# DLRM forward pass as a raw five-engine kernel: bottom MLP, embedding gather, pairwise dots, split-precision top MLP, with manual semaphores and scoped SBUF reuse

A Trainium2 kernel in raw Bass, reviewed for correctness before it was run.

## The reference

~~~python
import numpy as np
import jax
import jax.numpy as jnp
def _softmax(x, axis=-1):
    return jax.nn.softmax(x, axis=axis)
def _gelu(x):
    return jax.nn.gelu(x, approximate=True)
def _silu(x):
    return jax.nn.silu(x)
def _sigmoid(x):
    return jax.nn.sigmoid(x)
def _layernorm(x, axis=-1, eps=1e-05):
    m = jnp.mean(x, axis=axis, keepdims=True)
    v = jnp.var(x, axis=axis, keepdims=True)
    return (x - m) / jnp.sqrt(v + eps)
def _scatter_add(tgt, idx, src, axis=0):
    return tgt.at[idx].add(src)
def _segment_sum(src, seg, n):
    return jax.ops.segment_sum(src, seg, n)
kernel_name = 'mk_rec_standalone_d1_rec_r8_645f4d'
def setup_inputs(seed: int=0):
    np.random.seed(seed)
    _w = jnp.asarray
    def _rec_inputs():
        import jax
        import jax.numpy as jnp
        _rk = jax.random.key(seed)
        r_dense_x = 8.7408e-05 + 1.0001 * jax.random.normal(jax.random.fold_in(_rk, 1), (512, 13), jnp.float32)
        r_sparse_x = jnp.stack([jax.random.randint(jax.random.fold_in(jax.random.fold_in(_rk, 2), 0), (512,), 0, 49999, jnp.int32), jax.random.randint(jax.random.fold_in(jax.random.fold_in(_rk, 2), 1), (512,), 0, 6250, jnp.int32), jax.random.randint(jax.random.fold_in(jax.random.fold_in(_rk, 2), 2), (512,), 0, 6250, jnp.int32), jax.random.randint(jax.random.fold_in(jax.random.fold_in(_rk, 2), 3), (512,), 0, 49998, jnp.int32), jax.random.randint(jax.random.fold_in(jax.random.fold_in(_rk, 2), 4), (512,), 1, 49999, jnp.int32), jax.random.randint(jax.random.fold_in(jax.random.fold_in(_rk, 2), 5), (512,), 1, 6250, jnp.int32), jax.random.randint(jax.random.fold_in(jax.random.fold_in(_rk, 2), 6), (512,), 0, 49995, jnp.int32), jax.random.randint(jax.random.fold_in(jax.random.fold_in(_rk, 2), 7), (512,), 1, 6250, jnp.int32), jax.random.randint(jax.random.fold_in(jax.random.fold_in(_rk, 2), 8), (512,), 0, 6250, jnp.int32), jax.random.randint(jax.random.fold_in(jax.random.fold_in(_rk, 2), 9), (512,), 3, 49999, jnp.int32), jax.random.randint(jax.random.fold_in(jax.random.fold_in(_rk, 2), 10), (512,), 2, 49998, jnp.int32), jax.random.randint(jax.random.fold_in(jax.random.fold_in(_rk, 2), 11), (512,), 0, 49997, jnp.int32), jax.random.randint(jax.random.fold_in(jax.random.fold_in(_rk, 2), 12), (512,), 0, 6250, jnp.int32), jax.random.randint(jax.random.fold_in(jax.random.fold_in(_rk, 2), 13), (512,), 0, 49999, jnp.int32), jax.random.randint(jax.random.fold_in(jax.random.fold_in(_rk, 2), 14), (512,), 1, 49994, jnp.int32), jax.random.randint(jax.random.fold_in(jax.random.fold_in(_rk, 2), 15), (512,), 2, 6250, jnp.int32), jax.random.randint(jax.random.fold_in(jax.random.fold_in(_rk, 2), 16), (512,), 1, 6250, jnp.int32), jax.random.randint(jax.random.fold_in(jax.random.fold_in(_rk, 2), 17), (512,), 0, 6250, jnp.int32), jax.random.randint(jax.random.fold_in(jax.random.fold_in(_rk, 2), 18), (512,), 1, 6250, jnp.int32), jax.random.randint(jax.random.fold_in(jax.random.fold_in(_rk, 2), 19), (512,), 0, 49998, jnp.int32), jax.random.randint(jax.random.fold_in(jax.random.fold_in(_rk, 2), 20), (512,), 1, 6250, jnp.int32), jax.random.randint(jax.random.fold_in(jax.random.fold_in(_rk, 2), 21), (512,), 1, 49997, jnp.int32), jax.random.randint(jax.random.fold_in(jax.random.fold_in(_rk, 2), 22), (512,), 3, 49998, jnp.int32), jax.random.randint(jax.random.fold_in(jax.random.fold_in(_rk, 2), 23), (512,), 2, 6250, jnp.int32), jax.random.randint(jax.random.fold_in(jax.random.fold_in(_rk, 2), 24), (512,), 2, 6250, jnp.int32), jax.random.randint(jax.random.fold_in(jax.random.fold_in(_rk, 2), 25), (512,), 2, 49998, jnp.int32)], axis=1)
        return (r_dense_x, r_sparse_x)
    r_dense_x, r_sparse_x = _rec_inputs()
    def _L0_rec_setup():
        import jax, jax.numpy as jnp
        import numpy as np
        N_FEAT = 27
        LI = np.array([i for i in range(N_FEAT) for j in range(i)])
        LJ = np.array([j for i in range(N_FEAT) for j in range(i)])
        def _mlp(x, Ws, bs):
            for W, b in zip(Ws, bs):
                x = jax.nn.relu(x @ W + b)
            return x
        key = jax.random.key(seed)
        ks = jax.random.split(key, 32)
        B, V, D = (4096, 6250, 128)
        bot = [13, 512, 256, 128]
        top = [479, 1024, 1024, 512, 256, 1]
        inp = {'dense_x': jax.random.normal(ks[0], (B, 13), dtype=jnp.float32), 'sparse_x': jax.random.randint(ks[1], (B, 26), 0, V, dtype=jnp.int64), 'emb': jax.random.normal(ks[2], (26, V, D), dtype=jnp.float32) * 0.01}
        for i in range(3):
            inp[f'bw{i}'] = jax.random.normal(ks[3 + i], (bot[i], bot[i + 1]), dtype=jnp.float32) * (1.0 / np.sqrt(bot[i]))
            inp[f'bb{i}'] = jnp.zeros((bot[i + 1],), dtype=jnp.float32)
        for i in range(5):
            inp[f'tw{i}'] = jax.random.normal(ks[8 + i], (top[i], top[i + 1]), dtype=jnp.float32) * (1.0 / np.sqrt(top[i]))
            inp[f'tb{i}'] = jnp.zeros((top[i + 1],), dtype=jnp.float32)
        return inp
    _L0_rec_all = _L0_rec_setup()
    _L0_rec_in = {k: v for k, v in _L0_rec_all.items() if k in ('emb', 'bw0', 'bb0', 'bw1', 'bb1', 'bw2', 'bb2', 'tw0', 'tb0', 'tw1', 'tb1', 'tw2', 'tb2', 'tw3', 'tb3', 'tw4', 'tb4')}
    del _L0_rec_all
    return {'r_dense_x': r_dense_x, 'r_sparse_x': r_sparse_x, 'L0_rec_emb': _L0_rec_in['emb'], 'L0_rec_bw0': _L0_rec_in['bw0'], 'L0_rec_bb0': _L0_rec_in['bb0'], 'L0_rec_bw1': _L0_rec_in['bw1'], 'L0_rec_bb1': _L0_rec_in['bb1'], 'L0_rec_bw2': _L0_rec_in['bw2'], 'L0_rec_bb2': _L0_rec_in['bb2'], 'L0_rec_tw0': _L0_rec_in['tw0'], 'L0_rec_tb0': _L0_rec_in['tb0'], 'L0_rec_tw1': _L0_rec_in['tw1'], 'L0_rec_tb1': _L0_rec_in['tb1'], 'L0_rec_tw2': _L0_rec_in['tw2'], 'L0_rec_tb2': _L0_rec_in['tb2'], 'L0_rec_tw3': _L0_rec_in['tw3'], 'L0_rec_tb3': _L0_rec_in['tb3'], 'L0_rec_tw4': _L0_rec_in['tw4'], 'L0_rec_tb4': _L0_rec_in['tb4']}
def reference(r_dense_x, r_sparse_x, L0_rec_emb, L0_rec_bw0, L0_rec_bb0, L0_rec_bw1, L0_rec_bb1, L0_rec_bw2, L0_rec_bb2, L0_rec_tw0, L0_rec_tb0, L0_rec_tw1, L0_rec_tb1, L0_rec_tw2, L0_rec_tb2, L0_rec_tw3, L0_rec_tb3, L0_rec_tw4, L0_rec_tb4):
    import jax
    import jax.numpy as jnp
    def _L0_rec_ref(dense_x, sparse_x, emb, bw0, bb0, bw1, bb1, bw2, bb2, tw0, tb0, tw1, tb1, tw2, tb2, tw3, tb3, tw4, tb4):
        import jax, jax.numpy as jnp
        import numpy as np
        N_FEAT = 27
        LI = np.array([i for i in range(N_FEAT) for j in range(i)])
        LJ = np.array([j for i in range(N_FEAT) for j in range(i)])
        def _mlp(x, Ws, bs):
            for W, b in zip(Ws, bs):
                x = jax.nn.relu(x @ W + b)
            return x
        B = dense_x.shape[0]
        bot_out = _mlp(dense_x, [bw0, bw1, bw2], [bb0, bb1, bb2])
        gathered = jnp.take_along_axis(emb[None, :, :, :], sparse_x.T[None, :, :, None].astype(jnp.int32) * 0, 0) if False else jnp.stack([emb[t][sparse_x[:, t]] for t in range(emb.shape[0])], axis=1)
        features = jnp.concatenate([bot_out[:, None, :], gathered], axis=1)
        Z = jnp.einsum('bnd,bmd->bnm', features, features)
        interact = Z[:, LI, LJ]
        x = jnp.concatenate([bot_out, interact], axis=1)
        return _mlp(x, [tw0, tw1, tw2, tw3, tw4], [tb0, tb1, tb2, tb3, tb4])
    y = _L0_rec_ref(r_dense_x, r_sparse_x, L0_rec_emb, L0_rec_bw0, L0_rec_bb0, L0_rec_bw1, L0_rec_bb1, L0_rec_bw2, L0_rec_bb2, L0_rec_tw0, L0_rec_tb0, L0_rec_tw1, L0_rec_tb1, L0_rec_tw2, L0_rec_tb2, L0_rec_tw3, L0_rec_tb3, L0_rec_tw4, L0_rec_tb4)
    return y
_drawn_inputs = setup_inputs
def setup_inputs(seed=0):
    import zlib
    import numpy as np
    out = dict(_drawn_inputs(seed))
    spreads = {'L0_rec_bb0': (0.0, 0.282),
     'L0_rec_bb1': (0.0, 0.268),
     'L0_rec_bb2': (0.0, 0.1),
     'L0_rec_tb0': (0.0, 0.1),
     'L0_rec_tb1': (0.0, 0.1),
     'L0_rec_tb2': (0.0, 0.1),
     'L0_rec_tb3': (0.0, 0.1)}
    factors = {'L0_rec_emb': 4.327}
    for name, (base, spread) in spreads.items():
        noise = np.random.default_rng([zlib.crc32(name.encode()), seed]).standard_normal(out[name].shape)
        drawn = base * np.exp(spread * noise) if base else spread * noise
        out[name] = jnp.asarray(drawn.astype(out[name].dtype))
    for name, factor in factors.items():
        out[name] = (out[name] * factor).astype(out[name].dtype)
    return out
~~~

## The kernel

A first version; none has passed the check yet.

The kernel computes the whole recommendation model for 512 samples in four chunks of 128. It runs an fp32 bottom MLP, gathers 26 embedding rows per sample, forms all 351 pairwise dots and applies a five-layer top MLP. The weights of top layers 0 to 2 stay resident as float32r high and low halves, so each wide product takes three fast matmuls and keeps near-fp32 accuracy. SBUF space is recovered by scoping the bottom-MLP tensors and the weight staging ring, so that later working tensors reuse their bytes.

~~~python
from contextlib import ExitStack
import numpy as np
import concourse.bass as bass
from concourse import mybir
from concourse.alu_op_type import AluOpType as ALU
F32 = mybir.dt.float32
F32R = mybir.dt.float32r
I32 = mybir.dt.int32
U32 = mybir.dt.uint32
ACT = mybir.ActivationFunctionType
P = 128
BATCH, DENSE = 512, 13
CHUNKS = BATCH // P
TABLES, VOCAB, DIM = 26, 6250, 128
FEATS = TABLES + 1
SLOT = 32
LOT = 4
LOTS = -(-TABLES // LOT)
ACT_LOTS = (LOTS + 1) // 2
DVE_LOTS = LOTS // 2
GROUP = 4
BANK_GROUPS = 4
Z_BANKS = P // (GROUP * BANK_GROUPS)
HOPS = (FEATS - 1) // 2
PAIR_TILES = 3
PAIR_ROWS = FEATS * HOPS // PAIR_TILES
WRAP = FEATS + HOPS
BOT_TILE = PAIR_TILES
B0, B1, B2 = 512, 256, 128
T0, T1, T2, T3 = 1024, 1024, 512, 256
NB = 512
STAGES = 3
def pair_row_table():
    table = np.zeros((PAIR_ROWS, PAIR_TILES), np.uint32)
    for i in range(PAIR_TILES):
        for p in range(PAIR_ROWS):
            n = i * (FEATS // PAIR_TILES) + p // HOPS
            m = (n + p % HOPS + 1) % FEATS
            a, b = max(n, m), min(n, m)
            table[p, i] = DIM + a * (a - 1) // 2 + b
    return table
def flat(ap, offset, dims):
    return bass.AP(tensor=ap.tensor, offset=offset, ap=dims)
def after(eng, sem, count):
    if not isinstance(count, int) or count > 0:
        eng.wait_ge(sem, count)
def rec_kernel(nc, dense, sparse, emb, bw, bb, tw, tb, pair_rows, scratch, out):
    with ExitStack() as ctx:
        def sb(name, shape, dt=F32, scope=ctx):
            return scope.enter_context(nc.sbuf_tensor(name, shape, dt))
        def sem(name):
            return ctx.enter_context(nc.semaphore(name))
        w0h = sb("w0h", [P, PAIR_TILES + 1, T0], F32R)
        w0l = sb("w0l", [P, PAIR_TILES + 1, T0], F32R)
        w1h = sb("w1h", [P, T0 // P, T1], F32R)
        w1l = sb("w1l", [P, T0 // P, T1], F32R)
        w2h = sb("w2h", [P, T1 // P, T2], F32R)
        w2l = sb("w2l", [P, T1 // P, T2], F32R)
        w3 = sb("w3", [P, T2 // P, T3])
        w4 = sb("w4", [P, T3 // P])
        bias1 = sb("bias1", [P, T1])
        bias2 = sb("bias2", [P, T2])
        bias3 = sb("bias3", [P, T3 // P])
        bias4 = sb("bias4", [1, 1])
        ident = sb("ident", [P, P])
        botT = sb("botT", [P, BATCH])
        rows = sb("rows", [P, TABLES, DIM])
        featT = sb("featT", [P, P, SLOT])
        pairs = sb("pairs", [P, PAIR_TILES, P])
        out_row = sb("out_row", [1, BATCH])
        index_raw = sb("index_raw", [P, CHUNKS, TABLES], I32)
        index_tmp = sb("index_tmp", [P, CHUNKS, TABLES])
        index_base = sb("index_base", [P, CHUNKS, TABLES], I32)
        index = sb("index", [P, CHUNKS, TABLES], U32)
        pair_index = sb("pair_index", [PAIR_ROWS, PAIR_TILES], U32)
        with ExitStack() as early:
            x0 = sb("x0", [P, CHUNKS, DENSE], F32, early)
            x0T = sb("x0T", [DENSE, BATCH], F32, early)
            v0 = sb("v0", [DENSE, B0], F32, early)
            v1 = sb("v1", [P, B0 // P, B1], F32, early)
            v2 = sb("v2", [P, B1 // P, B2], F32, early)
            c0 = sb("c0", [P, B0 // P], F32, early)
            c1 = sb("c1", [P, B1 // P], F32, early)
            c2 = sb("c2", [P, 1], F32, early)
            h0T = sb("h0T", [P, B0 // P, BATCH], F32, early)
            h1T = sb("h1T", [P, B1 // P, BATCH], F32, early)
        dots = sb("dots", [FEATS, FEATS, P])
        y_evac = sb("y_evac", [P, 2, NB])
        y2T = sb("y2T", [P, T2 // P, P])
        y3T = sb("y3T", [P, T3 // P, P])
        with ExitStack() as early:
            stage = sb("stage", [P, STAGES, 1024], F32, early)
        xh = sb("xh", [P, PAIR_TILES + 1, P], F32R)
        xl = sb("xl", [P, PAIR_TILES + 1, P], F32R)
        yh = sb("yh", [P, 2, NB], F32R)
        yl = sb("yl", [P, 2, NB], F32R)
        def bank(name):
            return ctx.enter_context(nc.psum_tensor(name, [P, NB], F32))
        acc = [bank("acc0"), bank("acc1"), bank("acc2")]
        turned = [bank("turned0"), bank("turned1")]
        fz = [bank("fz0"), bank("fz1")]
        last = bank("last")
        s_sparse, s_dense, s_pidx, s_botw, s_topw, s_one = map(
            sem, ("sparse_in", "dense_in", "pair_index_in", "bottom_weights_in", "top_small_in", "ones_set"))
        s_base, s_ident0, s_ident, s_chain, s_index, s_pad = map(
            sem, ("index_base_set", "ident_zero", "ident_set", "index_chain", "index_ready", "pad_set"))
        s_stage = [sem(f"staged{i}") for i in range(STAGES)]
        s_wh, s_wl = sem("weight_hi"), sem("weight_lo")
        s_x0t, s_x0, s_l0b, s_h0, s_l1b, s_h1, s_l2b, s_bot = map(
            sem, ("x0_turned", "x0T_ready", "bot0_done", "h0_ready", "bot1_done", "h1_ready", "bot2_done",
                  "botT_ready"))
        s_gather = [sem(f"gathered{j}") for j in range(LOTS)]
        s_ft, s_fa, s_fd, s_fb = map(sem, ("lot_turned", "lot_copied_act", "lot_copied_dve", "bot_feature_copied"))
        s_z, s_za, s_zd = map(sem, ("dots_done", "dots_copied_act", "dots_copied_dve"))
        s_scr, s_pin = sem("scratch_written"), sem("pairs_in")
        s_xhb, s_xlb, s_xhp, s_xlp = map(sem, ("bot_hi", "bot_lo", "pairs_hi", "pairs_lo"))
        s_l = [sem(f"layer{i}_done") for i in range(5)]
        s_e = [sem(f"layer{i}_copied") for i in range(3)]
        s_t = [sem(f"layer{i}_turned") for i in range(3)]
        s_yh = [sem(f"layer{i}_hi") for i in range(2)]
        s_yl = [sem(f"layer{i}_lo") for i in range(2)]
        s_y2, s_y3, s_y4, s_out = map(sem, ("y2T_ready", "y3T_ready", "out_ready", "out_written"))
        def pair_piece(i):
            k = PAIR_ROWS + (i == PAIR_TILES - 1)
            return w0h[0:k, i, :], w0l[0:k, i, :], k
        pieces = [(w0h[:, BOT_TILE, :], w0l[:, BOT_TILE, :], P)]
        sources = [tw[0][0:P, :]]
        for k in range(T0 // P):
            pieces.append((w1h[:, k, :], w1l[:, k, :], P))
            sources.append(tw[1][k * P:(k + 1) * P, :])
        for k in range(0, T1 // P, 2):
            pieces.append((w2h[:, k:k + 2, :].rearrange("p k n -> p (k n)"),
                           w2l[:, k:k + 2, :].rearrange("p k n -> p (k n)"), P))
            sources.append(tw[2][k * P:(k + 2) * P, :].rearrange("(k p) n -> p k n", p=P))
        direct = len(pieces)
        pieces += [pair_piece(i) for i in range(PAIR_TILES)]
        total = len(pieces)
        def staged_count(n):
            return 16 * (n // STAGES + 1) + 16 * (n == total - 1)
        def dot_quadrant(z, s):
            at = z * GROUP * BANK_GROUPS + s
            to = dots[:, :, at:at + GROUP * (BANK_GROUPS - 1) + 1:GROUP].rearrange("n m g -> n g m")
            block_ = fz[z % 2][SLOT * s:SLOT * s + FEATS, 0:BANK_GROUPS * GROUP * FEATS]
            return to, block_.rearrange("n (g c) -> n g c", g=BANK_GROUPS)[:, :, s * FEATS:(s + 1) * FEATS]
        block = ctx.enter_context(nc.Block())
        @block.sync
        def _(sp):
            sp.dma_start(index_raw[:], sparse.rearrange("(c p) t -> p c t", p=P)).then_inc(s_sparse, 16)
            sp.dma_start(x0[:], dense.rearrange("(c p) d -> p c d", p=P)).then_inc(s_dense, 16)
            sp.dma_start(v0[:], bw[0]).then_inc(s_botw, 16)
            def load_piece(n):
                after(sp, s_wl, n - STAGES + 1)
                dst = stage[:, n % STAGES, :]
                if len(sources[n].shape) == 3:
                    dst = dst.rearrange("p (k n) -> p k n", k=2)
                sp.dma_start(dst, sources[n]).then_inc(s_stage[n % STAGES], 16)
            sp.dma_start(v1[:], bw[1].rearrange("(k p) n -> p k n", p=P)).then_inc(s_botw, 16)
            load_piece(0)
            sp.dma_start(v2[:], bw[2].rearrange("(k p) n -> p k n", p=P)).then_inc(s_botw, 16)
            load_piece(1)
            load_piece(2)
            sp.dma_start(pair_index[:], pair_rows).then_inc(s_pidx, 16)
            sp.dma_start(w3[:], tw[3].rearrange("(k p) n -> p k n", p=P)).then_inc(s_topw, 16)
            sp.dma_start(w4[:], tw[4].rearrange("(k p) n -> p (k n)", p=P), allow_slow_non_contiguous=True).then_inc(s_topw, 16)
            sp.dma_start(bias1[:], flat(tb[1], 0, [[0, P], [1, T1]])).then_inc(s_topw, 16)
            sp.dma_start(bias2[:], flat(tb[2], 0, [[0, P], [1, T2]])).then_inc(s_topw, 16)
            for n in range(STAGES, direct):
                load_piece(n)
            sp.wait_ge(s_wl, total - STAGES)
            sp.dma_start(stage[PAIR_ROWS:PAIR_ROWS + 1, (total - 1) % STAGES, :],
                         tb[0].rearrange("(o n) -> o n", o=1)).then_inc(s_stage[(total - 1) % STAGES], 16)
            def regroup(c):
                sp.wait_ge(s_za, Z_BANKS * (c + 1))
                sp.wait_ge(s_zd, Z_BANKS * (c + 1))
                after(sp, s_pin, 16 * PAIR_TILES * c)
                sp.dma_start(scratch[:, 0:FEATS, :], dots[:]).then_inc(s_scr, 16)
                sp.dma_start(scratch[:, FEATS:WRAP, :], dots[:, 0:HOPS, :]).then_inc(s_scr, 16)
                sp.wait_ge(s_scr, 32 * (c + 1))
                after(sp, s_xlp, c)
                if isinstance(c, int) and c == 0:
                    sp.wait_ge(s_one, 1)
                for i in range(PAIR_TILES):
                    tile_feats = FEATS // PAIR_TILES
                    src = flat(scratch, (i * tile_feats * (WRAP + 1) + 1) * P,
                               [[(WRAP + 1) * P, tile_feats], [P, HOPS], [1, P]])
                    sp.dma_start(pairs[0:PAIR_ROWS, i, :], src).then_inc(s_pin, 16)
            for c in range(CHUNKS):
                regroup(c)
            sp.wait_ge(s_y4, CHUNKS)
            sp.dma_start(out.rearrange("b o -> o b"), out_row[:]).then_inc(s_out, 16)
            sp.wait_ge(s_out, 16)
        @block.gpsimd
        def _(pool):
            pool.iota(index_base[:], pattern=[[0, CHUNKS], [VOCAB, TABLES]], base=0,
                      channel_multiplier=0).then_inc(s_base, 1)
            pool.memset(ident[:], 0.0).then_inc(s_ident0, 1)
            pool.wait_ge(s_ident0, 1)
            pool.affine_select(out=ident[:], in_=ident[:], compare_op=ALU.not_equal, fill=1.0, base=0,
                               pattern=[[-1, P]], channel_multiplier=1).then_inc(s_ident, 1)
            table = emb.rearrange("t v d -> (t v) d")
            def gather_chunk(c):
                for t in range(TABLES):
                    if t % LOT == 0:
                        after(pool, s_ft, LOTS * (c - 1) + t // LOT + 1)
                    pool.indirect_dma_start(
                        rows[:, t, :], None, table,
                        bass.IndirectOffsetOnAxis(ap=index[:, c, t:t + 1], axis=0)).then_inc(s_gather[t // LOT], 16)
            pool.wait_ge(s_index, 1)
            gather_chunk(0)
            pool.wait_ge(s_pidx, 16)
            for i in range(PAIR_TILES):
                n = direct + i
                pool.wait_ge(s_wl, n - STAGES + 1)
                pool.indirect_dma_start(
                    stage[0:PAIR_ROWS, n % STAGES, :], None, tw[0],
                    bass.IndirectOffsetOnAxis(ap=pair_index[:, i:i + 1], axis=0)).then_inc(s_stage[n % STAGES], 16)
            for c in range(1, CHUNKS):
                gather_chunk(c)
        @block.scalar
        def _(act):
            act.dma_start(c0[:], bb[0].rearrange("(k p) -> p k", p=P), allow_slow_non_contiguous=True).then_inc(s_botw, 16)
            act.dma_start(c1[:], bb[1].rearrange("(k p) -> p k", p=P), allow_slow_non_contiguous=True).then_inc(s_botw, 16)
            act.dma_start(c2[:], bb[2].rearrange("(k p) -> p k", p=P), allow_slow_non_contiguous=True).then_inc(s_botw, 16)
            act.dma_start(bias3[:], tb[3].rearrange("(k p) -> p k", p=P), allow_slow_non_contiguous=True).then_inc(s_topw, 16)
            act.dma_start(bias4[:], tb[4].rearrange("(o n) -> o n", o=1)).then_inc(s_topw, 16)
            def weight_hi(n):
                hi, _, k = pieces[n]
                act.wait_ge(s_stage[n % STAGES], staged_count(n))
                nc.scalar.copy(hi, stage[0:k, n % STAGES, :]).then_inc(s_wh, 1)
            def feature_lot(c, j):
                act.wait_ge(s_ft, LOTS * c + j + 1)
                w = min(LOT, TABLES - LOT * j)
                nc.scalar.copy(
                    featT[:, :, 1 + LOT * j:1 + LOT * j + w].rearrange("d b n -> d n b"),
                    fz[j % 2][:, 0:w * P].rearrange("d (n b) -> d n b", b=P)).then_inc(s_fa, 1)
            def dots_out(c):
                after(act, s_scr, 32 * c)
                for z in range(Z_BANKS):
                    act.wait_ge(s_z, Z_BANKS * c + z + 1)
                    for s in (0, 1):
                        ins = nc.scalar.copy(*dot_quadrant(z, s))
                    ins.then_inc(s_za, 1)
            def split_hi(layer, c, half):
                act.wait_ge(s_t[layer], 2 * c + half + 1)
                nc.scalar.activation(yh[:, half, :], turned[half][:], ACT.Relu).then_inc(s_yh[layer], 1)
            def bot_hi(c):
                after(act, s_l[0], 2 * c)
                nc.scalar.copy(xh[:, BOT_TILE, :], botT[:, c * P:(c + 1) * P]).then_inc(s_xhb, 1)
            def pairs_hi(c):
                act.wait_ge(s_pin, 16 * PAIR_TILES * (c + 1))
                after(act, s_l[0], 2 * c)
                nc.scalar.copy(xh[0:PAIR_ROWS + 1, 0:PAIR_TILES, :],
                               pairs[0:PAIR_ROWS + 1, :, :]).then_inc(s_xhp, 1)
            def layer2_out(c):
                act.wait_ge(s_t[2], c + 1)
                nc.scalar.activation(y2T[:].rearrange("p k b -> p (k b)"), turned[0][:],
                                     ACT.Relu).then_inc(s_y2, 1)
            def layer3_out(c):
                act.wait_ge(s_l[3], c + 1)
                for o in range(T3 // P):
                    ins = nc.scalar.activation(y3T[:, o, :], last[:, o * P:(o + 1) * P], ACT.Relu,
                                               bias=bias3[:, o:o + 1])
                ins.then_inc(s_y3, 1)
            def layer4_out(c):
                act.wait_ge(s_l[4], c + 1)
                nc.scalar.activation(out_row[0:1, c * P:(c + 1) * P], last[0:1, T3:T3 + P], ACT.Relu,
                                     bias=bias4[:]).then_inc(s_y4, 1)
            act.wait_ge(s_x0t, 1)
            nc.scalar.copy(x0T[:], turned[1][0:DENSE, :]).then_inc(s_x0, 1)
            act.wait_ge(s_botw, 6 * 16)
            for o in range(B0 // P):
                act.wait_ge(s_l0b, o + 1)
                nc.scalar.activation(h0T[:, o, :], (acc + [last])[o][:], ACT.Relu,
                                     bias=c0[:, o:o + 1]).then_inc(s_h0, 1)
            for o in range(B1 // P):
                act.wait_ge(s_l1b, o + 1)
                nc.scalar.activation(h1T[:, o, :], turned[o][:], ACT.Relu, bias=c1[:, o:o + 1]).then_inc(s_h1, 1)
            act.wait_ge(s_l2b, 1)
            nc.scalar.activation(botT[:], acc[0][:], ACT.Relu, bias=c2[:]).then_inc(s_bot, 1)
            act.wait_ge(s_pad, 1)
            lot = 0
            for n in range(direct):
                weight_hi(n)
                if n in (4, 7, 10):
                    feature_lot(0, lot)
                    lot += 2
            feature_lot(0, lot)
            act.wait_ge(s_topw, 6 * 16)
            def chunk(c):
                first = isinstance(c, int) and c == 0
                end = isinstance(c, int) and c == CHUNKS - 1
                if not first:
                    bot_hi(c)
                dots_out(c)
                if first:
                    for n in range(direct, total):
                        weight_hi(n)
                    act.wait_ge(s_wl, total)
                    bot_hi(c)
                else:
                    split_hi(1, c - 1, 1)
                    layer2_out(c - 1)
                pairs_hi(c)
                if not first:
                    layer3_out(c - 1)
                split_hi(0, c, 0)
                if not first:
                    layer4_out(c - 1)
                split_hi(0, c, 1)
                if not end:
                    for j in range(0, LOTS, 2):
                        feature_lot(c + 1, j)
                split_hi(1, c, 0)
            for c in range(CHUNKS):
                chunk(c)
            split_hi(1, CHUNKS - 1, 1)
            layer2_out(CHUNKS - 1)
            layer3_out(CHUNKS - 1)
            layer4_out(CHUNKS - 1)
        @block.vector
        def _(dve):
            nc.vector.memset(featT[:, :, FEATS:SLOT], 0.0).then_inc(s_pad, 1)
            nc.vector.memset(pairs[96:P, :, :], 1.0).then_inc(s_one, 1)
            dve.wait_ge(s_sparse, 16)
            nc.vector.tensor_scalar(index_tmp[:], index_raw[:], 0.0, float(VOCAB), ALU.is_lt,
                                    ALU.mult).then_inc(s_chain, 1)
            dve.wait_ge(s_chain, 1)
            nc.vector.tensor_tensor(index_tmp[:], index_tmp[:], index_raw[:], ALU.add).then_inc(s_chain, 1)
            dve.wait_ge(s_chain, 2)
            nc.vector.tensor_scalar(index_tmp[:], index_tmp[:], 0.0, float(VOCAB - 1), ALU.max,
                                    ALU.min).then_inc(s_chain, 1)
            dve.wait_ge(s_chain, 3)
            dve.wait_ge(s_base, 1)
            nc.vector.tensor_tensor(index[:], index_tmp[:], index_base[:], ALU.add).then_inc(s_index, 1)
            def weight_lo(n):
                hi, lo, k = pieces[n]
                dve.wait_ge(s_wh, n + 1)
                nc.vector.tensor_tensor(lo, stage[0:k, n % STAGES, :], hi.bitcast(F32),
                                        ALU.subtract).then_inc(s_wl, 1)
            def feature_lot(c, j):
                dve.wait_ge(s_ft, LOTS * c + j + 1)
                nc.vector.tensor_copy(
                    featT[:, :, 1 + LOT * j:1 + LOT * (j + 1)].rearrange("d b n -> d n b"),
                    fz[j % 2][:].rearrange("d (n b) -> d n b", b=P)).then_inc(s_fd, 1)
            def bot_feature(c):
                dve.wait_ge(s_ft, LOTS * c + 1)
                nc.vector.tensor_copy(featT[:, :, 0], botT[:, c * P:(c + 1) * P]).then_inc(s_fb, 1)
            def dots_out(c):
                after(dve, s_scr, 32 * c)
                for z in range(Z_BANKS):
                    dve.wait_ge(s_z, Z_BANKS * c + z + 1)
                    for s in (2, 3):
                        ins = nc.vector.tensor_copy(*dot_quadrant(z, s))
                    ins.then_inc(s_zd, 1)
            def bot_lo(c):
                dve.wait_ge(s_xhb, c + 1)
                nc.vector.tensor_tensor(xl[:, BOT_TILE, :], botT[:, c * P:(c + 1) * P],
                                        xh[:, BOT_TILE, :].bitcast(F32), ALU.subtract).then_inc(s_xlb, 1)
            def pairs_lo(c):
                dve.wait_ge(s_xhp, c + 1)
                nc.vector.tensor_tensor(xl[0:PAIR_ROWS + 1, 0:PAIR_TILES, :], pairs[0:PAIR_ROWS + 1, :, :],
                                        xh[0:PAIR_ROWS + 1, 0:PAIR_TILES, :].bitcast(F32),
                                        ALU.subtract).then_inc(s_xlp, 1)
            def copy_out(layer, c, half):
                if layer == 2:
                    dve.wait_ge(s_l[2], c + 1)
                    nc.vector.tensor_tensor(y_evac[:, 0, :], acc[2][:], bias2[:], ALU.add).then_inc(s_e[2], 1)
                    return
                dve.wait_ge(s_l[layer], 2 * c + half + 1)
                if layer == 0:
                    ins = nc.vector.tensor_copy(y_evac[:, half, :], acc[half][:])
                else:
                    ins = nc.vector.tensor_tensor(y_evac[:, half, :], acc[half][:],
                                                  bias1[:, half * NB:(half + 1) * NB], ALU.add)
                ins.then_inc(s_e[layer], 1)
            def split_lo(layer, c, half):
                dve.wait_ge(s_yh[layer], 2 * c + half + 1)
                nc.vector.scalar_tensor_tensor(out=yl[:, half, :], in0=turned[half][:], scalar=0.0,
                                               in1=yh[:, half, :].bitcast(F32), op0=ALU.max,
                                               op1=ALU.subtract).then_inc(s_yl[layer], 1)
            lot = 1
            for n in range(direct):
                weight_lo(n)
                if n in (5, 8, 11):
                    feature_lot(0, lot)
                    lot += 2
                if n == 2:
                    dve.wait_ge(s_bot, 1)
            bot_feature(0)
            dve.wait_ge(s_topw, 6 * 16)
            def chunk(c):
                first = isinstance(c, int) and c == 0
                end = isinstance(c, int) and c == CHUNKS - 1
                if not first:
                    bot_lo(c)
                dots_out(c)
                if first:
                    for n in range(direct, total):
                        weight_lo(n)
                    bot_lo(c)
                else:
                    split_lo(1, c - 1, 1)
                    copy_out(2, c - 1, 0)
                pairs_lo(c)
                for half in range(2):
                    copy_out(0, c, half)
                    split_lo(0, c, half)
                if not end:
                    for j in range(1, LOTS, 2):
                        feature_lot(c + 1, j)
                    bot_feature(c + 1)
                copy_out(1, c, 0)
                split_lo(1, c, 0)
                copy_out(1, c, 1)
            for c in range(CHUNKS):
                chunk(c)
            split_lo(1, CHUNKS - 1, 1)
            copy_out(2, CHUNKS - 1, 0)
        @block.tensor
        def _(pe):
            def turn_lot(c, j):
                w = min(LOT, TABLES - LOT * j)
                pe.wait_ge(s_gather[j], 16 * w * (c + 1))
                if j < 2:
                    after(pe, s_za, Z_BANKS * c)
                    after(pe, s_zd, Z_BANKS * c)
                elif j % 2 == 0:
                    pe.wait_ge(s_fa, ACT_LOTS * c + j // 2)
                else:
                    pe.wait_ge(s_fd, DVE_LOTS * c + j // 2)
                for i in range(w):
                    ins = nc.tensor.transpose(fz[j % 2][:, i * P:(i + 1) * P], rows[:, LOT * j + i, :], ident[:])
                ins.then_inc(s_ft, 1)
            def dots_of(c):
                pe.wait_ge(s_fa, ACT_LOTS * (c + 1))
                pe.wait_ge(s_fd, DVE_LOTS * (c + 1))
                pe.wait_ge(s_fb, c + 1)
                for z in range(Z_BANKS):
                    if z >= 2:
                        pe.wait_ge(s_za, Z_BANKS * c + z - 1)
                        pe.wait_ge(s_zd, Z_BANKS * c + z - 1)
                    for g in range(BANK_GROUPS):
                        b = (z * BANK_GROUPS + g) * GROUP
                        w = GROUP * FEATS
                        ins = nc.tensor.matmul(
                            fz[z % 2][:, g * w:(g + 1) * w].rearrange("n (s m) -> n s m", s=GROUP),
                            featT[:, b:b + GROUP, :].rearrange("d s n -> d (s n)"),
                            featT[:, b:b + GROUP, 0:FEATS], start=True, stop=True)
                    ins.then_inc(s_z, 1)
            def product(dst, ah, al, wh, wl, first, end):
                nc.tensor.matmul(dst, ah, wh, start=first, stop=False)
                nc.tensor.matmul(dst, ah, wl, start=False, stop=False)
                return nc.tensor.matmul(dst, al, wh, start=False, stop=end)
            def layer0(c, half, k, first=False, end=False):
                n = P if k == BOT_TILE else PAIR_ROWS + (k == PAIR_TILES - 1)
                cols = slice(half * NB, (half + 1) * NB)
                ins = product(acc[half][:], xh[0:n, k, :], xl[0:n, k, :], w0h[0:n, k, cols], w0l[0:n, k, cols],
                              first, end)
                if end:
                    ins.then_inc(s_l[0], 1)
            def upper(layer, half, k):
                wh, wl, dst = (w1h, w1l, acc[half]) if layer == 1 else (w2h, w2l, acc[2])
                cols = slice(half * NB, (half + 1) * NB)
                src, at = k // 4, slice((k % 4) * P, (k % 4 + 1) * P)
                ins = product(dst[:], yh[:, src, at], yl[:, src, at], wh[:, k, cols], wl[:, k, cols],
                              k == 0, k == T0 // P - 1)
                if k == T0 // P - 1:
                    ins.then_inc(s_l[layer], 1)
            def turn(layer, c, half):
                pe.wait_ge(s_e[layer], c + 1 if layer == 2 else 2 * c + half + 1)
                if layer == 0 and half == 0:
                    after(pe, s_y2, c)
                for i in range(NB // P):
                    ins = nc.tensor.transpose(turned[half][:, i * P:(i + 1) * P],
                                              y_evac[:, half, i * P:(i + 1) * P], ident[:])
                ins.then_inc(s_t[layer], 1)
            def split_ready(layer, c, half):
                pe.wait_ge(s_yh[layer], 2 * c + half + 1)
                pe.wait_ge(s_yl[layer], 2 * c + half + 1)
            def layer2(c):
                split_ready(1, c, 0)
                upper(2, 0, 0)
                turn(1, c, 1)
                for k in range(1, 4):
                    upper(2, 0, k)
                split_ready(1, c, 1)
                for k in range(4, 8):
                    upper(2, 0, k)
            def layer3(c):
                pe.wait_ge(s_y2, c + 1)
                after(pe, s_y4, c)
                for o in range(T3 // P):
                    for k in range(T2 // P):
                        ins = nc.tensor.matmul(last[:, o * P:(o + 1) * P], w3[:, k, o * P:(o + 1) * P],
                                               y2T[:, k, :], start=(k == 0), stop=(k == T2 // P - 1))
                ins.then_inc(s_l[3], 1)
            def layer4(c):
                pe.wait_ge(s_y3, c + 1)
                for k in range(T3 // P):
                    ins = nc.tensor.matmul(last[0:1, T3:T3 + P], w4[:, k:k + 1], y3T[:, k, :],
                                           start=(k == 0), stop=(k == T3 // P - 1))
                ins.then_inc(s_l[4], 1)
            pe.wait_ge(s_ident, 1)
            pe.wait_ge(s_dense, 16)
            for c in range(CHUNKS):
                ins = nc.tensor.transpose(turned[1][0:DENSE, c * P:(c + 1) * P], x0[:, c, :], ident[:])
            ins.then_inc(s_x0t, 1)
            pe.wait_ge(s_botw, 6 * 16)
            pe.wait_ge(s_x0, 1)
            for o in range(B0 // P):
                nc.tensor.matmul((acc + [last])[o][:], v0[:, o * P:(o + 1) * P], x0T[:], start=True,
                                 stop=True).then_inc(s_l0b, 1)
            for k in range(B0 // P):
                pe.wait_ge(s_h0, k + 1)
                for o in range(B1 // P):
                    ins = nc.tensor.matmul(turned[o][:], v1[:, k, o * P:(o + 1) * P], h0T[:, k, :],
                                           start=(k == 0), stop=(k == B0 // P - 1))
                    if k == B0 // P - 1:
                        ins.then_inc(s_l1b, 1)
            for k in range(B1 // P):
                pe.wait_ge(s_h1, k + 1)
                ins = nc.tensor.matmul(acc[0][:], v2[:, k, :], h1T[:, k, :], start=(k == 0),
                                       stop=(k == B1 // P - 1))
            ins.then_inc(s_l2b, 1)
            for j in range(LOTS):
                turn_lot(0, j)
            def chunk(c):
                first = isinstance(c, int) and c == 0
                end = isinstance(c, int) and c == CHUNKS - 1
                dots_of(c)
                if first:
                    pe.wait_ge(s_wl, total)
                    pe.wait_ge(s_topw, 6 * 16)
                else:
                    layer2(c - 1)
                pe.wait_ge(s_xhb, c + 1)
                pe.wait_ge(s_xlb, c + 1)
                layer0(c, 0, BOT_TILE, first=True)
                if not first:
                    turn(2, c - 1, 0)
                pe.wait_ge(s_xhp, c + 1)
                pe.wait_ge(s_xlp, c + 1)
                for k in range(PAIR_TILES):
                    layer0(c, 0, k, end=(k == PAIR_TILES - 1))
                if not first:
                    layer3(c - 1)
                layer0(c, 1, BOT_TILE, first=True)
                turn(0, c, 0)
                layer0(c, 1, 0)
                if not first:
                    layer4(c - 1)
                layer0(c, 1, 1)
                layer0(c, 1, 2, end=True)
                split_ready(0, c, 0)
                upper(1, 0, 0)
                turn(0, c, 1)
                steps = [(0, 1), (0, 2), (0, 3), (1, 0), (1, 1), (1, 2), (1, 3), (0, 4), (0, 5), (0, 6), (0, 7)]
                for at, (half, k) in enumerate(steps):
                    if (half, k) == (0, 4):
                        split_ready(0, c, 1)
                    upper(1, half, k)
                    if 2 <= at < 2 + LOTS and not end:
                        turn_lot(c + 1, at - 2)
                upper(1, 1, 4)
                upper(1, 1, 5)
                turn(1, c, 0)
                upper(1, 1, 6)
                upper(1, 1, 7)
            for c in range(CHUNKS):
                chunk(c)
            layer2(CHUNKS - 1)
            turn(2, CHUNKS - 1, 0)
            layer3(CHUNKS - 1)
            layer4(CHUNKS - 1)
_BOT = [("L0_rec_bw%d" % i, "L0_rec_bb%d" % i) for i in range(3)]
_TOP = [("L0_rec_tw%d" % i, "L0_rec_tb%d" % i) for i in range(5)]
_INS = ["r_dense_x", "r_sparse_x", "L0_rec_emb"] + [n for pair in _BOT + _TOP for n in pair]
def kernel(**inputs):
    import concourse.bacc as bacc
    from concourse.bass_utils import run_bass_kernel_spmd as run
    nc = bacc.Bacc("TRN2", target_bir_lowering=False, num_devices=1)
    arrays, aps = {}, {}
    for name in _INS:
        a = np.ascontiguousarray(inputs[name])
        arrays["in_" + name] = a
        aps[name] = nc.dram_tensor("in_" + name, a.shape, mybir.dt.from_np(a.dtype), kind="ExternalInput").ap()
    arrays["pair_rows"] = pair_row_table()
    pair_rows = nc.dram_tensor("pair_rows", (PAIR_ROWS, PAIR_TILES), U32, kind="ExternalInput").ap()
    scratch = nc.dram_tensor("pair_scratch", (FEATS, WRAP, P), F32, kind="Internal").ap()
    out = nc.dram_tensor("out_y", (BATCH, 1), F32, kind="ExternalOutput").ap()
    rec_kernel(nc, aps["r_dense_x"], aps["r_sparse_x"], aps["L0_rec_emb"],
               [aps[w] for w, _ in _BOT], [aps[b] for _, b in _BOT],
               [aps[w] for w, _ in _TOP], [aps[b] for _, b in _TOP], pair_rows, scratch, out)
    result = run(nc, [arrays], core_ids=[0])
    return result.results[0]["out_y"]
~~~

## The check

The check is the build for the chip, then a run in the instruction-level simulator with its race detector on. The run must end, and the outputs must be finite and agree with the reference within bounds. The ways it can end:

A. it passes
B. a data race: two accesses to the same memory (SBUF, PSUM or DRAM) that nothing orders, a PSUM bank conflict among them
C. a semaphore race: a wait that different increments can meet, or an increment or clear that is not ordered with a wait and can change what the wait sees
D. deadlock or hang: instructions wait on each other for ever, whether the build finds the cycle, the simulator stops, or the run times out
E. NaN or inf turns up in an output or on the way
F. wrong values: finite, but they differ from the reference by more than the check allows
G. a read of memory that was never written or still holds another tile's data, or an access out of bounds
H. the build refuses the kernel: no space, an operand or instruction that the hardware rules do not allow, or a check of the builder such as low-precision accumulation
I. the chip stops the program with an error

## The review, before the run

**SBUF layout (highest risk).** The long-lived tensors, up to `pair_index`, take about 178.9 kB per partition. Peak use is about 212.2 kB against about 208 KiB, so the kernel just fits, and only because scoped tensors are reused.

Two reuse regions need an ordering proof.

- **`xh`, `xl`, `yh`, `yl` over `stage`.** Both are 12,288 bytes. The first write is `bot_hi(0)`, after `act.wait_ge(s_wl, total)`, so every staging read and DMA is over. Safe.
- **`dots`, `y_evac`, `y2T`, `y3T`, then `stage`, over the first `early` scope.**
  - The early scope is 208 + 2048 + 2048 + 4096 + 1024 + 28 + 8192 + 4096 = 21,740 bytes before padding.
  - The tensors ahead of `stage` sum to 13,824 + 4096 + 2048 + 1024 = 20,992 bytes.
  - `stage` therefore begins 748 bytes before `h1T` ends, and 32-byte padding widens this to about 832.
  - The tail of `h1T[:, 1, :]`, roughly columns 325 to 511, shares bytes with the first 187 or so columns of `stage[:, 0, :]`.

Nothing orders the users of those bytes through `s_stage` before `h1T` is written.

- `load_piece(0)` calls `after(sp, s_wl, n - STAGES + 1)` with count -2, so its DMA starts at once.
- ScalarE writes `nc.scalar.activation(h1T[:, o, :], turned[o][:], ...)` after waiting only on `s_x0t`, `s_botw`, `s_l0b` and `s_l1b`.
- PE then reads `h1T` for bottom layer 2.
- The first wait on `s_stage[0]` is in `weight_hi(0)`, after all of this.
- Waiting for `s_botw` may not help. `v2` follows piece 0 on the SP queue, but the Trainium skill's DMA page says completion is not FIFO per issuing engine.

If the DMA lands first, `h1T` overwrites part of `tw[0][0:128]` before it is split. If it lands late, it corrupts `h1T`. This place deserves the least trust.

The other early aliases close. `dots` is first written after `s_z`, which follows every bottom matmul on PE. DVE has also waited for `s_bot`, so ScalarE's reads of `c0` to `c2` are over.

**Staging ring.** There are 13 direct pieces and 16 in total. Reloading slot n waits for `s_wl >= n-2`, so piece n-3 is finished. Piece 15 waits for 112 = 6·16 + 16, which includes the `tb[0]` row. Counts agree.

**Other DMA counts.** `s_botw` and `s_topw` each reach 96 from six DMAs. `s_gather[j]` advances by 64 per chunk (32 for lot 6), `s_scr` by 32 and `s_pin` by 48. Every wait takes a full total, and `scratch`, `pairs`, `rows` and `dots` each have a reuse wait.

**PSUM.** Eight banks are used. Top-MLP results in `acc`, `turned` and `last` are overwritten only after `s_e`, `split_ready`, `s_y2`, `s_y3` or `s_y4`. ScalarE and DVE read one `fz` bank together in `dots_out`, but at partitions 0–63 and 64–127. The skill's PSUM page calls different quadrants safe. A checker working on whole banks could object.

**Deadlock.** The PE order `turn(0,c,0)`, `layer4(c-1)`, `split_ready(0,c,0)` matches ScalarE's `layer3_out`, `split_hi`, `layer4_out` and DVE's copies. `turn_lot(c+1, j)` precedes the end of layer 1 half 0, so DVE's feature lots can proceed. No cycle found.

**Indices and layout.** The flat source step `(WRAP+1)*P` selects row n, column n+1+h, with maximum column 39 < 40. This matches `pair_row_table`. Row 117 of `pairs` stays 1.0 for the bias. Clamped indices plus base stay below 162,500, exact in fp32.

**Uninitialised reads.** Feature columns 27–31 are zeroed and only written weight rows are read. Safe.

**Numerics.** Three split products per tile should be accurate.

**Build doubts.** `pairs[0:PAIR_ROWS, i, :]` is [117,128] while its source is [9,13,128]. The `w4` load merges `(k n)` with n = 1. Either could be refused.

Chances: A 8%, B 70%, C 2%, D 2%, E 1%, F 5%, G 2%, H 9%, I 1%.

Forecast: B

## The result

The version read memory that it had not written, or went out of bounds.

~~~text
RuntimeError: Attempt to read data for sbuf tensor stage (id: 43) accessed memory that's potentially conflicting with
  - h1T (line 50, 
~~~

## The repair

A later version passed the same check. Against the failing version:

~~~diff
--- before.py
+++ after.py
@@ -67,7 +67,6 @@
         rows = sb("rows", [P, TABLES, DIM])
         featT = sb("featT", [P, P, SLOT])
         pairs = sb("pairs", [P, PAIR_TILES, P])
-        out_row = sb("out_row", [1, BATCH])
         index_raw = sb("index_raw", [P, CHUNKS, TABLES], I32)
         index_tmp = sb("index_tmp", [P, CHUNKS, TABLES])
         index_base = sb("index_base", [P, CHUNKS, TABLES], I32)
@@ -88,6 +87,7 @@
         y_evac = sb("y_evac", [P, 2, NB])
         y2T = sb("y2T", [P, T2 // P, P])
         y3T = sb("y3T", [P, T3 // P, P])
+        out_row = sb("out_row", [1, BATCH])
         with ExitStack() as early:
             stage = sb("stage", [P, STAGES, 1024], F32, early)
         xh = sb("xh", [P, PAIR_TILES + 1, P], F32R)
@@ -105,6 +105,8 @@
         s_base, s_ident0, s_ident, s_chain, s_index, s_pad = map(
             sem, ("index_base_set", "ident_zero", "ident_set", "index_chain", "index_ready", "pad_set"))
         s_stage = [sem(f"staged{i}") for i in range(STAGES)]
+        s_pair = [sem(f"pair_weights_in{i}") for i in range(PAIR_TILES)]
+        s_brow = sem("bias_row_in")
         s_wh, s_wl = sem("weight_hi"), sem("weight_lo")
         s_x0t, s_x0, s_l0b, s_h0, s_l1b, s_h1, s_l2b, s_bot = map(
             sem, ("x0_turned", "x0T_ready", "bot0_done", "h0_ready", "bot1_done", "h1_ready", "bot2_done",
@@ -135,8 +137,13 @@
         direct = len(pieces)
         pieces += [pair_piece(i) for i in range(PAIR_TILES)]
         total = len(pieces)
-        def staged_count(n):
-            return 16 * (n // STAGES + 1) + 16 * (n == total - 1)
+        def piece_in(eng, n):
+            if n < direct:
+                eng.wait_ge(s_stage[n % STAGES], 16 * (n // STAGES + 1))
+            else:
+                eng.wait_ge(s_pair[n - direct], 16)
+            if n == total - 1:
+                eng.wait_ge(s_brow, 16)
         def dot_quadrant(z, s):
             at = z * GROUP * BANK_GROUPS + s
             to = dots[:, :, at:at + GROUP * (BANK_GROUPS - 1) + 1:GROUP].rearrange("n m g -> n g m")
@@ -168,7 +175,7 @@
                 load_piece(n)
             sp.wait_ge(s_wl, total - STAGES)
             sp.dma_start(stage[PAIR_ROWS:PAIR_ROWS + 1, (total - 1) % STAGES, :],
-                         tb[0].rearrange("(o n) -> o n", o=1)).then_inc(s_stage[(total - 1) % STAGES], 16)
+                         tb[0].rearrange("(o n) -> o n", o=1)).then_inc(s_brow, 16)
             def regroup(c):
                 sp.wait_ge(s_za, Z_BANKS * (c + 1))
                 sp.wait_ge(s_zd, Z_BANKS * (c + 1))
@@ -213,7 +220,7 @@
                 pool.wait_ge(s_wl, n - STAGES + 1)
                 pool.indirect_dma_start(
                     stage[0:PAIR_ROWS, n % STAGES, :], None, tw[0],
-                    bass.IndirectOffsetOnAxis(ap=pair_index[:, i:i + 1], axis=0)).then_inc(s_stage[n % STAGES], 16)
+                    bass.IndirectOffsetOnAxis(ap=pair_index[:, i:i + 1], axis=0)).then_inc(s_pair[i], 16)
             for c in range(1, CHUNKS):
                 gather_chunk(c)
         @block.scalar
@@ -225,7 +232,7 @@
             act.dma_start(bias4[:], tb[4].rearrange("(o n) -> o n", o=1)).then_inc(s_topw, 16)
             def weight_hi(n):
                 hi, _, k = pieces[n]
-                act.wait_ge(s_stage[n % STAGES], staged_count(n))
+                piece_in(act, n)
                 nc.scalar.copy(hi, stage[0:k, n % STAGES, :]).then_inc(s_wh, 1)
             def feature_lot(c, j):
                 act.wait_ge(s_ft, LOTS * c + j + 1)
~~~

## Which parts matter

Each of these was run through the same check:

- only the part of the repair at lines 91 to 91 (from `with ExitStack() as early:`) of the failing version: was refused by the build ("ValueError: Tensor name 'out_row' already used (TensorDebugInfo(tensor_name='out_row', format='NC', shape=VecI64([1, 512]))) /   line 592, in kernel: rec_kernel(nc, aps["r_dense_x"], aps["r_sparse_x"], aps["L0_rec_emb"], /   line 91, in rec_kernel: out_row = sb("out_row", [1, BATCH])")
- only the part of the repair at lines 108 to 108 (from `s_wh, s_wl = sem("weight_hi"), sem("weight_lo")`) of the failing version: read memory that it had not written, or went out of bounds, as before
- the repair without its part at lines 70 to 70 (from `out_row = sb("out_row", [1, BATCH])`) of the failing version: was refused by the build ("ValueError: Tensor name 'out_row' already used (TensorDebugInfo(tensor_name='out_row', format='NC', shape=VecI64([1, 512]))) /   line 599, in kernel: rec_kernel(nc, aps["r_dense_x"], aps["r_sparse_x"], aps["L0_rec_emb"], /   line 91, in rec_kernel: out_row = sb("out_row", [1, BATCH])")
- the repair without its part at lines 171 to 171 (from `tb[0].rearrange("(o n) -> o n", o=1)).then_inc(s_stage[(total - 1) % S`) of the failing version: deadlocked ("DeadlockException: Deadlock detected! / simulate(): machine quiescent with 28 timeline(s) still parked — deadlock: /   core 0 I-1136: parked on SemWait { wait: SyncWait { sync_type: semaphore, id: 120, ant_name: Some("weight_lo"), wait_mode: sem_ge_imm, wait_value: Some(16), wait_reg: None }, receive_overhead_ns: 12 }")

## Why

The fault is an address overlap between two SBUF tensors that are in use over the same stretch of the program. `with ExitStack() as early:` releases `x0` to `h1T` while the kernel is still laying out memory, before any instruction is emitted. Whatever is allocated next starts at the same base.

Count bytes per partition from that base. The tensors ahead of `h1T` take 208 + 2048 + 2048 + 4096 + 1024 + 28 + 8192 = 17,644, and `h1T` takes 4096, so it ends at 21,740. If each tensor is rounded up to 32 bytes, it ends at 21,824. The later tensors `dots`, `y_evac`, `y2T` and `y3T` take 13,824 + 4096 + 2048 + 1024 = 20,992, and `stage` starts there. The first 748 to 832 bytes of `stage[:, 0, :]` are therefore the tail of `h1T[:, 1, :]`.

Both tensors are busy at once:

- On the sync engine, `load_piece(0)` calls `after(sp, s_wl, n - STAGES + 1)` with a count of -2, which emits no wait. The load into slot 0 is issued before the `v2` load.
- On ScalarE, `nc.scalar.activation(h1T[:, o, :], turned[o][:], ACT.Relu, bias=c1[:, o:o + 1])` writes the shared bytes on the second trip of its two-trip loop (o = 1). No wait on `s_stage` stands before it.
- Later in ScalarE's code, `weight_hi(0)` waits for `s_stage[0]` and reads `stage[0:k, n % STAGES, :]`.

The tool message names a read of `stage` that conflicts with `h1T`. `weight_hi(0)` is the first read of `stage` in the code, and slot 0 is the only slot that overlaps. The message fits the order in which the DMA landed first, `h1T` then overwrote part of it, and the read met bytes that belonged to `h1T`. The printed text is cut off and does not show the reading instruction.

The repair moves `out_row` from before the early scope to just ahead of `stage`. Its 2048 bytes put `stage` at 23,040 from the base, past 21,824 under either padding. In absolute terms `stage` stays where it was and the early tensors move down by 2048 bytes. This is a cure, because `h1T` and `stage` no longer share a byte. `out_row` now lies over the tail of `h1T`, but it is first written in `layer4_out`, after the bottom layers are finished.

The new semaphores `s_pair` and `s_brow`, with `piece_in`, change no address. For `n < direct` they give the same wait as before, so they do not order piece 0 against `h1T`. Adding only the semaphore declarations gave the same failure.

The run that lacks the part at line 171 deadlocked for a reason of its own. The `tb[0]` row then still raises `s_stage`, while `weight_hi(15)` waits on `s_brow`, which nothing raises. `s_wl` stops at 15, and the printed wait for 16 is never met; it fits PE's `pe.wait_ge(s_wl, total)`.

The two runs that touched `out_row` on one side only were refused because the name was declared twice, so they say nothing about the move. The smallest repair of this overlap would be the move alone, both halves together (not run). It removes this overlap by arithmetic. Whether the failing version would then pass with `s_stage` still shared between two DMA queues is not settled.

## On a chip

It can do harm on a chip too. The load of piece 0 has landed by the time `h1T` is written, so part of `tw[0]` is replaced by bottom-layer activations before it is split, and the outputs come out wrong with nothing to report it. This rests on the byte count and the waits in the code, and on the Trainium skill's DMA page, which says that each DMA engine's semaphore increment lands only after every earlier write from that engine. No hardware run is shown.

## The review in hindsight

The review found the cause and chose another letter. It summed both sides of the reused region, found that `stage` begins before `h1T` ends, and showed that `load_piece(0)` has no wait. That byte count was the deciding step, and the tool names the same two tensors.

The slip came after it. The review wrote "Nothing orders the users of those bytes", gave B 70% and G 2%, and did not say which check would speak first. Its own sentence "If the DMA lands first, `h1T` overwrites part of `tw[0][0:128]` before it is split" already describes `weight_hi(0)` reading, through `stage`, bytes last written as `h1T`. A simulator that refuses reads of bytes belonging to an earlier tile stops there, unless another check speaks earlier.

Code order and the wait for `s_botw` set that path. `h1T` is written only after `s_botw` reaches 96, which includes the `v2` load issued after piece 0 on the same queue and over the same 16 DMA engines; each engine's increment lands only after its earlier writes, so piece 0 had landed.

## What to carry to other kernels

When a scoped SBUF allocation is released during layout and its bytes are reused, sum both sides of the region and compare the byte range of each old tensor with that of each new one. For every pair that overlaps, find the wait that puts the last use of the old tensor before the first write of the new one; a prefetch DMA with no wait is the first suspect. To forecast the failure, follow the overlap to the first read, since a simulator that tracks which tensor owns the bytes can stop there with a memory-conflict error rather than a race report.
